# A change to a kernel

A Trainium2 kernel in Tile for eight cores. Each change is traced through the code before it is run; then its result is given, and at the end why.

## The inputs

From the reference program:

~~~python
kernel_name = 'mk_adj_resnorm_d2_adj_128_c4e846'
def setup_float32(seed: int = 0):
    np.random.seed(seed)
    _w = jnp.asarray
    def _rec_inputs():
        import jax
        import jax.numpy as jnp
        _gk = jax.random.key(0)
        x = -0.0003929 + 0.9999 * jax.random.normal(jax.random.fold_in(_gk, 1), (16, 1024, 128), jnp.float32)
        _a = jax.random.bernoulli(jax.random.fold_in(_gk, 2), 0.015625, (1024, 1024))
        _a = jnp.logical_or(_a, jnp.swapaxes(_a, -1, -2))
        _a = jnp.logical_or(_a, jnp.eye(1024, dtype=bool))
        _af = _a.astype(jnp.float32)
        _af = _af * jax.random.uniform(jax.random.fold_in(_gk, 3), (1024, 1024), jnp.float32, 0.05, 0.00012207)
        adj = _af
        return x, adj
    x, adj = _rec_inputs()
    def _L0_gnn_setup():
        import jax, jax.numpy as jnp
        import numpy as np
        key = jax.random.key(0)
        k1, k2, k3, k4 = jax.random.split(key, 4)
        B, N, F_in, F_out = (16, 8192, 128, 128)
        x = jax.random.normal(k1, (B, N, F_in), dtype=jnp.float32)
        adj = jax.random.uniform(k2, (N, N), dtype=jnp.float32) / N
        stdv = 1.0 / np.sqrt(F_in)
        weight = jax.random.uniform(k3, (F_in, F_out), dtype=jnp.float32, minval=-stdv, maxval=stdv)
        bias = jax.random.uniform(k4, (F_out,), dtype=jnp.float32, minval=-stdv, maxval=stdv)
        return {'x': x, 'adj': adj, 'weight': weight, 'bias': bias}
    _L0_gnn_all = _L0_gnn_setup()
    _L0_gnn_in = {k: v for k, v in _L0_gnn_all.items() if k in ('weight', 'bias', )}
    del _L0_gnn_all
    def _L1_gnn_setup():
        import jax, jax.numpy as jnp
        import numpy as np
        B, N, D = (32, 1024, 128)
        TIME_STEP = 5
        key = jax.random.key(0)
        ks = jax.random.split(key, 12)
        s2 = 1.0 / np.sqrt(2 * D)
        s1 = 1.0 / np.sqrt(D)
        return {'input': jax.random.normal(ks[0], (B, N, D), jnp.float32), 'in_matrix': jax.random.uniform(ks[1], (N, N), jnp.float32), 'out_matrix': jax.random.uniform(ks[2], (N, N), jnp.float32), 'w3_w': jax.random.normal(ks[3], (D, 2 * D), jnp.float32) * s2, 'w3_b': jnp.zeros((D,), jnp.float32), 'u3_w': jax.random.normal(ks[4], (D, D), jnp.float32) * s1, 'u3_b': jnp.zeros((D,), jnp.float32), 'w4_w': jax.random.normal(ks[5], (D, 2 * D), jnp.float32) * s2, 'w4_b': jnp.zeros((D,), jnp.float32), 'w5_w': jax.random.normal(ks[6], (D, 2 * D), jnp.float32) * s2, 'w5_b': jnp.zeros((D,), jnp.float32), 'u5_w': jax.random.normal(ks[7], (D, D), jnp.float32) * s1, 'u5_b': jnp.zeros((D,), jnp.float32), 'time_step': TIME_STEP}
    _L1_gnn_all = _L1_gnn_setup()
    _L1_gnn_in = {k: v for k, v in _L1_gnn_all.items() if k in ('w3_w', 'w3_b', 'u3_w', 'u3_b', 'w4_w', 'w4_b', 'w5_w', 'w5_b', 'u5_w', 'u5_b', )}
    del _L1_gnn_all
    return {
        "x": x,
        "adj": adj,
        "L0_gnn_weight": _L0_gnn_in["weight"],
        "L0_gnn_bias": _L0_gnn_in["bias"],
        "L1_gnn_w3_w": _L1_gnn_in["w3_w"],
        "L1_gnn_w3_b": _L1_gnn_in["w3_b"],
        "L1_gnn_u3_w": _L1_gnn_in["u3_w"],
        "L1_gnn_u3_b": _L1_gnn_in["u3_b"],
        "L1_gnn_w4_w": _L1_gnn_in["w4_w"],
        "L1_gnn_w4_b": _L1_gnn_in["w4_b"],
        "L1_gnn_w5_w": _L1_gnn_in["w5_w"],
        "L1_gnn_w5_b": _L1_gnn_in["w5_b"],
        "L1_gnn_u5_w": _L1_gnn_in["u5_w"],
        "L1_gnn_u5_b": _L1_gnn_in["u5_b"],
    }
def setup_inputs():
    return {k: jnp.asarray(v).astype(jnp.bfloat16) for k, v in setup_float32(0).items()}
~~~

## The kernel

This version passes the check below.

~~~python
import concourse.bass as bass
from concourse import mybir
from concourse.kernels.custom_comms.operand import get_peer_info
from concourse.libnrt import PhysicalAddress, logical_to_physical_core_id
from concourse.masks import make_identity
BF16 = mybir.dt.bfloat16
F32 = mybir.dt.float32
ACTF = mybir.ActivationFunctionType
ALU = mybir.AluOpType
ET = mybir.EngineType
N = 1024
D = 128
KB = 8
STEPS = 5
EPS = 1e-5
def rank_address(arm, rank):
    logical = arm.logical - arm.logical % 8 + rank
    return PhysicalAddress.from_phys(logical_to_physical_core_id(logical, arm.node_id_4), node_id=arm.node_id_4)
def input_shard_spec():
    return {"x": (("core_a", "core_b", "hbm"), None, None)}
def kernel(tc, ins, outs):
    nc = tc.nc
    out = outs[0]
    x = ins["x"]
    with (
        tc.sbuf_pool(name="const", bufs=1) as const,
        tc.sbuf_pool(name="work", bufs=2) as work,
        tc.sbuf_pool(name="state", bufs=1) as state,
        tc.psum_pool(name="pbig", bufs=3) as pbig,
        tc.psum_pool(name="prz", bufs=2) as prz,
        tc.psum_pool(name="phv", bufs=2) as phv,
        tc.psum_pool(name="ptr", bufs=1) as ptr,
    ):
        adjT = [const.tile([128, KB, 512], BF16, name=f"adjT{j}") for j in range(2)]
        xs = [const.tile([128, KB, D], BF16, name=f"x{b}") for b in range(2)]
        def load_adj(i):
            nc.sync.dma_start_transpose(out=adjT[i // 2][:, :, (i % 2) * 256 : (i % 2 + 1) * 256], in_=ins["adj"][i * 256 : (i + 1) * 256, :])
        w0 = const.tile([128, D], BF16, name="w0")
        brow = const.tile([1, D], BF16, name="brow")
        wsb = {}
        for k in ("w3_w", "w4_w", "w5_w", "u3_w", "u5_w"):
            wsb[k] = const.tile([128, 256 if k[0] == "w" else 128], BF16, name=k)
        load_adj(0)
        nc.sync.dma_start(out=xs[0][:], in_=x[0].rearrange("(k p) d -> p k d", p=128))
        load_adj(1)
        nc.scalar.dma_start(out=w0[:], in_=ins["L0_gnn_weight"][:, :])
        nc.scalar.dma_start(out=brow[:], in_=ins["L0_gnn_bias"].rearrange("(o d) -> o d", o=1))
        nc.sync.dma_start(out=xs[1][:], in_=x[1].rearrange("(k p) d -> p k d", p=128))
        load_adj(2)
        load_adj(3)
        for k in ("w3_w", "w4_w", "w5_w", "u3_w", "u5_w"):
            nc.sync.dma_start(out=wsb[k][:], in_=ins["L1_gnn_" + k][:, :])
        bcol = {}
        for k in ("w3_b", "w4_b", "w5_b", "u3_b", "u5_b"):
            t = const.tile([128, 1], BF16, name=k)
            nc.sync.dma_start(out=t[:], in_=ins["L1_gnn_" + k].rearrange("(p o) -> p o", o=1))
            bcol[k] = t
        ident = const.tile([128, 128], BF16, name="ident")
        make_identity(nc, ident[:])
        nident = const.tile([128, 128], BF16, name="nident")
        nc.vector.tensor_scalar(nident[:], ident[:], -1.0, None, op0=ALU.mult)
        ones = const.tile([1, 128], BF16, name="ones")
        nc.vector.memset(ones[:], 1.0)
        brow4 = const.tile([1, 4, D], BF16, name="brow4")
        for i in range(4):
            nc.vector.tensor_copy(brow4[:, i, :], brow[:])
        eps = const.tile([128, 1], F32, name="eps")
        nc.vector.memset(eps[:], EPS)
        neghalf = const.tile([128, 8], F32, name="neghalf")
        nc.vector.memset(neghalf[:], -0.5)
        center = const.tile([128, 128], BF16, name="center")
        nc.vector.tensor_scalar(center[:], ident[:], 1.0 / D, None, op0=ALU.subtract)
        bz = const.tile([128, 1], F32, name="bz")
        nc.gpsimd.tensor_add(bz[:], bcol["w3_b"][:], bcol["u3_b"][:])
        br = const.tile([128, 1], F32, name="br")
        nc.gpsimd.tensor_add(br[:], bcol["w4_b"][:], bcol["u3_b"][:])
        bh = const.tile([128, 1], F32, name="bh")
        nc.gpsimd.tensor_add(bh[:], bcol["w5_b"][:], bcol["u5_b"][:])
        wT = const.tile([128, 5, 128], BF16, name="wT")
        W4T, WDT, W5T, U3T, U5T = [wT[:, i, :] for i in range(5)]
        hN0 = [state.tile([128, KB, D], BF16, name=f"hN0_{b}") for b in range(2)]
        hN = [[state.tile([128, KB, D], BF16, name=f"hN_{b}_{i}") for i in range(2)] for b in range(2)]
        hT0 = [[state.tile([128, 512], BF16, name=f"hT0_{b}_{j}") for j in range(2)] for b in range(2)]
        curN = [hN0[0], hN0[1]]
        curT = [[hT0[b][j] for j in range(2)] for b in range(2)]
        def mm_adj(ps, src, j, ks):
            for k in ks:
                nc.tensor.matmul(ps[:], lhsT=src[:, k, :], rhs=adjT[j][:, k, :], start=(k == 0), stop=(k == KB - 1))
        wz = const.tile([128, 512], BF16, name="wz")
        nc.vector.memset(wz[:], 0.0)
        def warm(n):
            pw = phv.tile([128, 512], F32, name="hv")
            for _ in range(n):
                nc.tensor.matmul(pw[:], lhsT=wz[:, :128], rhs=wz[:], start=True, stop=True)
        mT = [[None, None], [None, None]]
        padj = [[None, None], [None, None]]
        def adj_part(b, j, half, ks=None):
            ks = ks or range(4 * half, 4 * half + 4)
            if ks[0] == 0:
                padj[b][j] = pbig.tile([128, 512], F32, name="big")
            mm_adj(padj[b][j], curN[b], j, ks)
            if ks[-1] == KB - 1:
                mT[b][j] = work.tile([128, 512], BF16, name=f"mT{j}")
                nc.scalar.activation(mT[b][j][:], padj[b][j][:], ACTF.Copy)
        G = {}
        def g1(b, j, lo=0, w=512):
            prz_t = prz.tile([128, 512], F32, name="rz")
            sl = slice(lo, lo + w)
            nc.tensor.matmul(prz_t[:, :w], lhsT=U3T, rhs=curT[b][j][:, sl], start=True, stop=False)
            nc.tensor.matmul(prz_t[:, :w], lhsT=W4T, rhs=mT[b][j][:, sl], start=False, stop=True)
            r = work.tile([128, 512], BF16, name=f"r{j}")
            nc.scalar.activation(r[:, :w], prz_t[:, :w], ACTF.Sigmoid, bias=br[:])
            G[b, j, lo] = dict(rz=prz_t, r=r)
        def g2(b, j, lo=0, w=512):
            g = G[b, j, lo]
            sl = slice(lo, lo + w)
            nc.tensor.matmul(g["rz"][:, :w], lhsT=WDT, rhs=mT[b][j][:, sl], start=False, stop=True, skip_group_check=True)
            z = work.tile([128, 512], BF16, name=f"z{j}")
            rh = work.tile([128, 512], BF16, name=f"rh{j}")
            nc.vector.tensor_mul(rh[:, :w], g["r"][:, :w], curT[b][j][:, sl])
            nc.scalar.activation(z[:, :w], g["rz"][:, :w], ACTF.Sigmoid, bias=bz[:])
            hv = phv.tile([128, 512], F32, name="hv")
            nc.tensor.matmul(hv[:, :w], lhsT=W5T, rhs=mT[b][j][:, sl], start=True, stop=False)
            g.update(z=z, rh=rh, hv=hv)
        def g3(b, j, lo=0, w=512):
            g = G[b, j, lo]
            sl = slice(lo, lo + w)
            nc.tensor.matmul(g["hv"][:, :w], lhsT=U5T, rhs=g["rh"][:, :w], start=False, stop=True)
            hvs = work.tile([128, 512], BF16, name=f"hvs{j}")
            nc.scalar.activation(hvs[:, :w], g["hv"][:, :w], ACTF.Tanh, bias=bh[:])
            d = work.tile([128, 512], BF16, name=f"d{j}")
            nc.vector.tensor_sub(d[:, :w], hvs[:, :w], curT[b][j][:, sl])
            nc.vector.tensor_mul(d[:, :w], g["z"][:, :w], d[:, :w])
            hn = work.tile([128, 512], BF16, name=f"hT_{b}_{j}")
            nc.vector.tensor_add(hn[:, :w], curT[b][j][:, sl], d[:, :w])
            g["hn"] = hn
        def g4(b, j, t):
            nc.sync.dma_start_transpose(out=hN[b][t % 2][:, 4 * j : 4 * j + 4, :], in_=G[b, j, 0]["hn"][:])
            curT[b][j] = G[b, j, 0]["hn"]
            curN[b] = hN[b][t % 2]
        everys = [state.tile([128, 8, 256], BF16, name=f"every{c}") for c in range(8)]
        E = {}
        POOLS = dict(big=pbig, rz=prz, hv=phv, tr=ptr)
        def bank(key, shape=(128, 512)):
            E[key] = POOLS[BANKS[key]].tile(list(shape), F32, name=BANKS[key])
            return E[key]
        def first(p, b, q, what, eng):
            cols = slice(256 * q, 256 * q + 256)
            half = slice(256 * (q % 2), 256 * (q % 2) + 256)
            if what == "s1":
                py = bank(p + "py")
                for k in range(KB):
                    nc.tensor.matmul(py[:, :256], lhsT=xs[b][:, k, :], rhs=adjT[q // 2][:, k, half], start=(k == 0), stop=(k == KB - 1))
            elif what == "yc":
                E[p + "yT"] = state.tile([128, 256], BF16, name=p + "yT")
                if eng == "A":
                    nc.scalar.activation(E[p + "yT"][:], E[p + "py"][:, :256], ACTF.Copy)
                else:
                    nc.vector.tensor_copy(E[p + "yT"][:], E[p + "py"][:, :256])
            elif what == "sa":
                ps = bank(p + "ps", (128, 4, 128))
                nc.tensor.matmul(ps[:, :2, :], lhsT=ident[:], rhs=xs[b][:, 2 * q : 2 * q + 2, :], start=True, stop=False)
            elif what == "sb":
                ps = E[p + "ps"]
                for i in range(2):
                    nc.tensor.matmul(ps[:, i, :], lhsT=E[p + "yT"][:, i * 128 : (i + 1) * 128], rhs=w0[:], start=False, stop=False, skip_group_check=True)
                nc.tensor.matmul(ps[:, :2, :], lhsT=ones[:], rhs=brow4[:, :2, :], start=False, stop=True)
            elif what == "bn":
                E[p + "st"] = state.tile([128, 2, 6], F32, name=p + "st")
                for i in range(2):
                    nc.vector.bn_stats(E[p + "st"][:, i, :], E[p + "ps"][:, i, :])
            elif what == "ag":
                E[p + "ag"] = state.tile([128, 2, 2], F32, name=p + "ag")
                E[p + "rs"] = state.tile([128, 2], F32, name=p + "rs")
                for i in range(2):
                    nc.vector.bn_aggr(E[p + "ag"][:, i, :], E[p + "st"][:, i, :])
            elif what == "sq":
                if eng == "A":
                    nc.scalar.activation(E[p + "rs"][:], E[p + "ag"][:, :, 1], ACTF.Sqrt, bias=eps[:])
                else:
                    nc.gpsimd.tensor_scalar(E[p + "rs"][:], E[p + "ag"][:, :, 1], EPS, None, op0=ALU.add)
                    nc.gpsimd.tensor_tensor(E[p + "rs"][:], E[p + "rs"][:], neghalf[:, :2], op=ALU.pow)
            elif what == "rc":
                nc.vector.reciprocal(E[p + "rs"][:], E[p + "rs"][:])
            elif what == "nb":
                E[p + "nb"] = state.tile([128, 2], F32, name=p + "nb")
                nc.vector.scalar_tensor_tensor(E[p + "nb"][:], E[p + "ag"][:, :, 0], -1.0, E[p + "rs"][:], op0=ALU.mult, op1=ALU.mult)
            elif what in ("n0", "n1"):
                i = int(what[1])
                dst, src = hN0[b][:, 2 * q + i, :], E[p + "ps"][:, i, :]
                scale, bias = E[p + "rs"][:, i : i + 1], E[p + "nb"][:, i : i + 1]
                if eng == "A":
                    nc.scalar.activation(dst, src, ACTF.Identity, bias=bias, scale=scale)
                else:
                    nc.vector.tensor_scalar(dst, src, scale, bias, op0=ALU.mult, op1=ALU.add)
            elif what == "tp":
                E[p + "tr"] = ptr.tile([128, 4, 128], BF16, name="tr")
                for i in range(2):
                    nc.tensor.transpose(E[p + "tr"][:, i, :], hN0[b][:, 2 * q + i, :], ident[:])
            elif what == "tc":
                dst, src = hT0[b][q // 2][:, half], E[p + "tr"][:, :2, :].rearrange("p k d -> p (k d)")
                if eng == "A":
                    nc.scalar.activation(dst, src, ACTF.Copy)
                else:
                    nc.vector.tensor_copy(dst, src)
        def weights(what, eng):
            groups = {
                "1": [
                    [("w4_w", 0, ident), ("w4_w", 1, ident)],
                    [("w3_w", 0, ident), ("w3_w", 1, ident), ("w4_w", 0, nident), ("w4_w", 1, nident)],
                    [("w5_w", 0, ident), ("w5_w", 1, ident)],
                ],
                "2": [[("u3_w", 0, ident)], [("u5_w", 0, ident)]],
            }[what[1]]
            n = len(groups)
            if what[0] == "p":
                pw = bank("pw" + what[1], (128, 4, 128))
                for g, terms in enumerate(groups):
                    for i, (name, h, rhs) in enumerate(terms):
                        nc.tensor.matmul(pw[:, g, :], lhsT=wsb[name][:, 128 * h : 128 * h + 128], rhs=rhs[:], start=(i == 0), stop=(i == len(terms) - 1))
            else:
                dst, src = wT[:, (0 if what[1] == "1" else 3) :, :][:, :n, :], E["pw" + what[1]][:, :n, :]
                if eng == "A":
                    nc.scalar.activation(dst, src, ACTF.Copy)
                else:
                    nc.vector.tensor_copy(dst, src)
        def tail_adj(p, b, j, lo, w, t, parts, i):
            if i == 0:
                E[p + "pb"] = pbig.tile([128, 512], F32, name="big")
            src = hN0[b] if t < 0 else hN[b][t % 2]
            for k in range(KB // parts * i, KB // parts * (i + 1)):
                nc.tensor.matmul(E[p + "pb"][:, :w], lhsT=src[:, k, :], rhs=adjT[j][:, k, lo : lo + w], start=(k == 0), stop=(k == KB - 1))
        def tail_copy(p, b, j, lo, w, eng):
            if w == 512 or (b, j, w) not in E:
                E[(b, j, w)] = mT[b][j] = work.tile([128, 512], BF16, name=f"mT{j}")
            dst, src = mT[b][j][:, lo : lo + w], E[p + "pb"][:, :w]
            if eng == "A":
                nc.scalar.activation(dst, src, ACTF.Copy)
            else:
                nc.vector.tensor_copy(dst, src)
        def tail_gate(p, b, j, lo, w, what, t):
            last = t == STEPS - 1
            sl = slice(lo, lo + w)
            def sb(n):
                return state.tile([128, w], BF16, name=p + n) if last else work.tile([128, 512], BF16, name=f"{n}{j}")
            if what in ("g1", "w5") and p + "h" not in E:
                E[p + "h"], E[p + "m"] = curT[b][j], mT[b][j]
            if what == "g1":
                E[p + "rz"] = prz.tile([128, 512], F32, name="rz")
            h, m = E[p + "h"][:, sl], E[p + "m"][:, sl]
            if what == "g1":
                nc.tensor.matmul(E[p + "rz"][:, :w], lhsT=U3T, rhs=h, start=True, stop=False)
                nc.tensor.matmul(E[p + "rz"][:, :w], lhsT=W4T, rhs=m, start=False, stop=True)
            elif what == "ra":
                E[p + "r"] = sb("r")
                nc.scalar.activation(E[p + "r"][:], E[p + "rz"][:, :w], ACTF.Sigmoid, bias=br[:])
            elif what == "wd":
                nc.tensor.matmul(E[p + "rz"][:, :w], lhsT=WDT, rhs=m, start=False, stop=True, skip_group_check=True)
            elif what == "za":
                E[p + "z"] = sb("z")
                nc.scalar.activation(E[p + "z"][:], E[p + "rz"][:, :w], ACTF.Sigmoid, bias=bz[:])
            elif what == "rh":
                E[p + "rh"] = sb("rh")
                nc.vector.tensor_mul(E[p + "rh"][:], E[p + "r"][:], h)
            elif what == "w5":
                E[p + "hv"] = phv.tile([128, 512], F32, name="hv")
                nc.tensor.matmul(E[p + "hv"][:, :w], lhsT=W5T, rhs=m, start=True, stop=False)
            elif what == "u5":
                nc.tensor.matmul(E[p + "hv"][:, :w], lhsT=U5T, rhs=E[p + "rh"][:], start=False, stop=True)
            elif what == "ta":
                E[p + "hvs"] = sb("hvs")
                nc.scalar.activation(E[p + "hvs"][:], E[p + "hv"][:, :w], ACTF.Tanh, bias=bh[:])
            elif what == "ds":
                E[p + "d"] = sb("d")
                nc.vector.tensor_sub(E[p + "d"][:], E[p + "hvs"][:], h)
            elif what == "dm":
                nc.vector.tensor_mul(E[p + "d"][:], E[p + "z"][:], E[p + "d"][:])
            elif what == "da":
                hn = work.tile([128, 512], BF16, name=f"hT_{b}_{j}")
                nc.vector.tensor_add(hn[:], h, E[p + "d"][:])
                curT[b][j] = hn
        def tail_turn(p, b, j, t, what):
            if what == "tp":
                E[p + "tr"] = ptr.tile([128, 4, 128], BF16, name="tr")
                for i in range(4):
                    nc.tensor.transpose(E[p + "tr"][:, i, :], curT[b][j][:, i * 128 : (i + 1) * 128], ident[:])
            else:
                nc.vector.tensor_copy(hN[b][t % 2][:, 4 * j : 4 * j + 4, :], E[p + "tr"][:])
        def tail_norm(c, g, b, j, lo, off, what):
            p = f"N{c}_"
            every = everys[c]
            src = every[:, 0, :]
            if what == "mm":
                pool = dict(big=pbig, rz=prz, hv=phv, tr=ptr)[NORM_POOLS[c]]
                ps = E[p + "ps"] = pool.tile([128, 4, 128], F32, name=NORM_POOLS[c])
                terms = [(curT[b][j], lo), (hT0[b][j], lo), (E[g + "d"], off)]
                for i in range(2):
                    for n, (t, o) in enumerate(terms):
                        nc.tensor.matmul(ps[:, i, :], lhsT=t[:, o + i : o + 256 : 2], rhs=center[:], start=(n == 0), stop=(n == 2))
                E[p + "ag"] = state.tile([128, 2, 2], F32, name=p + "ag")
                E[p + "rs"] = state.tile([128, 2], F32, name=p + "rs")
                return
            ps, ag, rs = E[p + "ps"], E[p + "ag"], E[p + "rs"]
            if what == "sq":
                sq = work.tile([128, 128], BF16, name="sq")
                nc.scalar.activation(sq[:], ps[:, 0, :], ACTF.Square, scale=D**-0.5, accum_out=ag[:, 0, 1:2])
            elif what == "bn":
                E[p + "st"] = state.tile([128, 6], F32, name=p + "st")
                nc.vector.bn_stats(E[p + "st"][:], ps[:, 1, :])
            elif what == "ag":
                nc.vector.bn_aggr(ag[:, 1, :], E[p + "st"][:])
            elif what == "pa":
                if c < POOL_NORMS:
                    nc.gpsimd.tensor_scalar(rs[:], ag[:, :, 1], EPS, None, op0=ALU.add)
                else:
                    nc.scalar.activation(rs[:], ag[:, :, 1], ACTF.Sqrt, bias=eps[:])
            elif what == "pw":
                if c < POOL_NORMS:
                    nc.gpsimd.tensor_tensor(rs[:], rs[:], neghalf[:, :2], op=ALU.pow)
                else:
                    nc.vector.reciprocal(rs[:], rs[:])
            elif what == "nm":
                nc.vector.tensor_mul(src.rearrange("p (k d) -> p k d", d=D), ps[:, :2, :], rs[:].unsqueeze(2).broadcast_to([128, 2, 128]))
            elif what == "sd":
                rows = slice(512 * j + lo, 512 * j + lo + 256)
                for arm in tc.SwitchCoreId([ET.Pool, ET.SP]):
                    r = arm.logical % 8
                    root = rank_address(arm, 0)
                    if r != 0:
                        to = get_peer_info(arm.pa, root)
                        tcc.remote_dma(every[:, r, :], src, remote_sem=tcc.sems[c], pid=to.peer_pid, routing_id=to.peer_routing_id, dma_engine_mask=to.peer_dma_mask)
                    else:
                        total = sum(get_peer_info(rank_address(arm, q), root).peer_dma_mask.bit_count() for q in range(1, 8))
                        tcc.wait_entry_barrier(synchronizes=[])
                        tcc.wait_inc(tcc.sems[c], total, acquire=[every[:, 1:, :]])
                        o = out.rearrange("(r b) n d -> b r n d", b=2)[b, :, rows, :]
                        nc.sync.dma_start(out=o.rearrange("r (p k) d -> p r (k d)", p=128), in_=every[:])
        GATES = {
            "A0": (0, 0, 0, 512, 3), "A1": (0, 1, 0, 512, 3), "B0": (1, 0, 0, 512, 3), "B1": (1, 1, 0, 512, 3),
            "LA0": (0, 0, 0, 512, 4), "LA1": (0, 1, 0, 512, 4), "LB0": (1, 0, 0, 512, 4),
            "LB10": (1, 1, 0, 256, 4), "LB11": (1, 1, 256, 256, 4),
        }
        for b, n in enumerate("AB"):
            for j in range(2):
                GATES[f"h{n}{j}"] = (b, j, 0, 512, 0)
        PRODUCTS = {
            "Bj0": (1, 0, 0, 512, 2, 2), "Bj1": (1, 1, 0, 512, 2, 2), "Aj0": (0, 0, 0, 512, 3, 2), "Aj1": (0, 1, 0, 512, 3, 2),
            "LBj0": (1, 0, 0, 512, 3, 2), "LBj10": (1, 1, 0, 256, 3, 2), "LBj11": (1, 1, 256, 256, 3, 2),
            "hAj0": (0, 0, 0, 512, -1, 4), "hAj1": (0, 1, 0, 512, -1, 4), "hBj0": (1, 0, 0, 512, -1, 4), "hBj1": (1, 1, 0, 512, -1, 4),
            "gAj0": (0, 0, 0, 512, 0, 2), "gAj1": (0, 1, 0, 512, 0, 2),
        }
        NORMS = [
            ("LA0_", 0, 0, 0, 0), ("LA0_", 0, 0, 256, 256), ("LA1_", 0, 1, 0, 0), ("LA1_", 0, 1, 256, 256),
            ("LB0_", 1, 0, 0, 0), ("LB0_", 1, 0, 256, 256), ("LB10_", 1, 1, 0, 0), ("LB11_", 1, 1, 256, 0),
        ]
        NORM_POOLS = ["tr", "big", "tr", "big", "hv", "big", "big", "big"]
        POOL_NORMS = 6
        def tail_op(name, eng, pend):
            p, what = name.rsplit("_", 1) if "_" in name else ("", name)
            if what == "tbl":
                nc.scalar.activation(scr[:], eps[:], ACTF.Sigmoid if pend is None else ACTF.Sqrt)
            elif not p:
                weights(what, eng)
            elif p[0] == "s":
                first(p + "_", int(p[1]), int(p[2]), what, eng)
            elif p == "B1p":
                tail_turn(p, pend[0], pend[1], pend[2], what)
            elif p[0] == "N":
                tail_norm(int(p[1:]), *NORMS[int(p[1:])], what)
            elif p in PRODUCTS:
                b, j, lo, w, t, parts = PRODUCTS[p]
                if what == "mc":
                    tail_copy(p + "_", b, j, lo, w, eng)
                else:
                    tail_adj(p + "_", b, j, lo, w, t, parts, int(what[1]))
            elif what in ("tp", "tc"):
                b, j, lo, w, t = GATES[p]
                tail_turn(p + "_", b, j, t, what)
            else:
                b, j, lo, w, t = GATES[p]
                tail_gate(p + "_", b, j, lo, w, what, t)
        BANKS = {
            "s00_py": "rz", "s00_ps": "hv", "s01_py": "hv", "s01_ps": "rz", "s02_py": "big", "s02_ps": "rz", "s03_py": "big", "s03_ps": "rz",
            "s10_py": "big", "s10_ps": "big", "s11_py": "big", "s11_ps": "rz", "s12_py": "big", "s12_ps": "hv", "s13_py": "hv", "s13_ps": "rz", "pw1":
            "hv", "pw2": "rz",
        }
        HEAD = """
            s00_s1:P s01_sa:P s00_sa:P s00_yc:A s00_sb:P s02_sa:P s01_s1:P s00_bn:V s00_ag:V s00_sq:A s00_rc:V s01_yc:A s11_s1:P s00_nb:V s00_n0:V
            s01_sb:P s11_yc:A s10_s1:P s01_bn:V s01_ag:V s01_sq:A s12_s1:P s01_rc:V s01_nb:V s01_n0:A s02_s1:P s12_yc:A s01_n1:A s10_yc:A s01_tp:P
            s03_sa:P s02_yc:A s03_s1:P s01_tc:A s02_sb:P s03_yc:A s10_sa:P s10_sb:P s02_bn:V s00_n1:A s03_sb:P s13_s1:P s02_ag:V s03_bn:V s02_sq:A
            s02_rc:V s03_ag:V s02_nb:V s10_bn:V s03_sq:A s00_tp:P s12_sa:P s13_yc:A s12_sb:P s10_ag:V s02_n1:A hAj0_a0:P s03_rc:V s03_nb:V s00_tc:A
            s03_n1:V hAj0_a1:P s02_n0:A s12_bn:V s10_sq:A hAj0_a2:P s03_n0:V s10_rc:V p2:P s03_tp:P s10_nb:V hAj1_a0:P c2:A s10_n0:V s12_ag:V s10_n1:A
            s11_sa:P s11_sb:P s12_sq:G s03_tc:A hBj0_a0:P s11_bn:V s10_tp:P hAj0_a3:P s11_ag:V s12_nb:V s11_sq:A s12_n0:V p1:P tbl:A s10_tc:V s11_rc:V
            s02_tp:P s11_nb:V s13_sa:P s13_sb:P hAj1_a1:P s13_bn:V hAj0_mc:A hAj1_a2:P s13_ag:V s02_tc:A c1:V s13_sq:G hAj1_a3:P s12_n1:A s11_n0:A
            hA0_w5:P s11_n1:A s12_tp:P hBj1_a0:P s13_nb:V s12_tc:V s13_n1:V hA0_g1:P hAj1_mc:V hBj0_a1:P hA0_ra:A hBj0_a2:P hA0_rh:V s11_tp:P hA1_w5:P
            s11_tc:V hA0_u5:P s13_n0:V hA0_wd:P hA0_ta:A hBj1_a1:P hA0_za:A hBj1_a2:P hA0_ds:V hBj1_a3:P hA0_dm:V s13_tp:P hA1_g1:P hBj1_mc:V
            hBj0_a3:P s13_tc:V hA1_ra:A hA0_da:V hB1_g1:P hBj0_mc:A hA1_rh:V hA1_wd:P hB1_w5:P hA1_za:A hA1_u5:P hA0_tp:P hA1_ta:A hB0_g1:P hA0_tc:V
            gAj1_a0:P hA1_ds:V hB0_ra:A hA1_dm:V hB1_ra:A hA1_da:V gAj0_a0:P hB1_rh:V hB0_rh:V hA1_tp:P hB1_u5:P hA1_tc:V hB0_w5:P hB1_ta:A hB0_u5:P
            hB0_wd:P hB0_ta:A gAj0_a1:P hB1_ds:V hB0_za:A hB0_ds:V gAj1_a1:P gAj0_mc:A hB0_dm:V hB0_da:V hB1_wd:P gAj1_mc:V hB0_tp:P hB1_za:A hB0_tc:V
            hB1_dm:V hB1_da:V
        """.split()
        TAIL = """
            A0_g1:P A0_w5:P A0_ra:A A1_g1:P A1_w5:P A0_rh:V A1_ra:A A0_wd:P A0_u5:P A0_za:A Bj0_a0:P A1_rh:V A0_ta:A A1_u5:P A0_ds:V B1p_tp:P A1_ta:A
            A1_wd:P A0_dm:V Bj1_a0:P B1p_tc:V A1_za:A A1_ds:V A1_dm:V Bj0_a1:P A0_da:V A1_da:V A0_tp:P Bj0_mc:A Bj1_a1:P A0_tc:V Aj0_a0:P Bj1_mc:V
            A1_tp:P B0_g1:P A1_tc:V B1_g1:P B0_ra:A Aj0_a1:P B1_ra:A B0_rh:V B1_rh:V B0_w5:P Aj0_mc:A B0_u5:P B0_wd:P B0_ta:A Aj1_a0:P B0_za:A B0_ds:V
            B1_w5:P B0_dm:V LA0_g1:P B0_da:V B1_u5:P LA0_ra:A B1_wd:P Aj1_a1:P B1_ta:A LA0_rh:V B1_za:A B1_ds:V LA0_w5:P Aj1_mc:V LA0_u5:P B0_tp:P
            LA0_ta:A LA0_wd:P B1_dm:V LA1_g1:P B0_tc:V LA0_za:A B1_da:V LBj0_a0:P LA0_ds:V LA1_ra:A LA0_dm:V LA1_rh:V B1_tp:P LA1_w5:P B1_tc:V
            LA1_u5:P LBj0_a1:P LA1_ta:A LA1_ds:V N0_mm:P LBj0_mc:A LA1_wd:P N0_bn:V N1_mm:P N0_sq:A N0_ag:V LA1_za:A LB0_g1:P N0_pa:G N1_bn:V N0_pw:G
            N1_sq:A N1_ag:V LB0_w5:P LA1_dm:V LB0_ra:A LBj10_a0:P N1_pa:G N0_nm:V N1_pw:G N3_mm:P LB0_rh:V N2_mm:P N3_bn:V N3_sq:A N0_sd:G N1_nm:V
            LB0_u5:P N2_sq:A LB0_wd:P N2_bn:V LB0_ta:A LBj11_a0:P N2_ag:V N3_ag:V N2_pa:G LB0_za:A LBj10_a1:P N1_sd:G LB0_ds:V N2_pw:G LBj11_a1:P
            LB0_dm:V LBj10_mc:V N3_pa:G N4_mm:P N2_nm:V N3_pw:G LB10_g1:P LBj11_mc:V N4_sq:A N5_mm:P N4_bn:V LB10_ra:A N2_sd:G N3_nm:V LB11_g1:P
            N5_sq:A LB10_w5:P N4_ag:V LB10_rh:V LB11_ra:A N4_pa:G N5_bn:V LB10_u5:P N4_pw:G N5_ag:V LB11_wd:P LB11_rh:V LB10_ta:A LB10_wd:P N3_sd:G
            LB11_za:A N4_nm:V N5_pa:G LB10_za:A LB10_ds:V LB11_w5:P N5_pw:G LB11_u5:P LB10_dm:V LB11_ta:A N6_mm:P N4_sd:G N5_nm:V tbl:A LB11_ds:V
            LB11_dm:V N6_bn:V N7_mm:P N6_ag:V N5_sd:G N6_sq:A N7_bn:V N6_pa:A N7_sq:A N7_ag:V N6_pw:V N7_pa:A N6_nm:V N7_pw:V N6_sd:G N7_nm:V N7_sd:G
        """.split()
        scr = const.tile([128, 1], F32, name="scr")
        pend = None
        with tc.manual_schedule(engines={ET.PE}):
            warm(11)
            with tc.manual_schedule(engines={ET.Activation, ET.DVE}):
                nc.scalar.activation(scr[:], eps[:], ACTF.Sqrt)
                for op in HEAD:
                    tail_op(*op.split(":"), pend)
            for b in range(2):
                curN[b] = hN[b][0]
            G[1, 1, 0] = dict(hn=curT[1][1])
            g4(1, 1, 0)
            ahead = False
            for ph in range(2, 2 * STEPS - 4):
                t, Y = ph // 2, ph % 2
                X = 1 - Y
                if not ahead:
                    g1(Y, 0)
                adj_part(X, 0, 0)
                g2(Y, 0)
                g3(Y, 0)
                g4(Y, 0, t)
                g1(Y, 1)
                adj_part(X, 1, 0)
                g2(Y, 1)
                adj_part(X, 0, 1)
                g3(Y, 1)
                adj_part(X, 1, 1, range(4, 7))
                ahead = ph < 2 * STEPS - 5
                if ahead:
                    g1(X, 0)
                adj_part(X, 1, 1, range(7, 8))
                if ahead:
                    g4(Y, 1, t)
                pend = (Y, 1, t)
        curT[1][1] = G[1, 1, 0]["hn"]
        with (
            tc.collective(replica_groups=[list(range(8))], shared_outs=[e[:] for e in everys], sems=8) as tcc,
            tc.manual_schedule(engines={ET.PE, ET.Activation, ET.DVE, ET.Pool}),
        ):
            for op in TAIL:
                tail_op(*op.split(":"), pend)
~~~

## The check

Each version is built for the chip and then run in the instruction-level simulator with its race detector on. The run must end, and the outputs must be finite and agree with the reference within bounds. A version can fail by a data race, a semaphore race, a deadlock, NaN or inf, wrong values, a read of memory that it has not written, or a refusal by the build. The simulator fills memory that was never written with NaN and refuses most reads of bytes that still belong to an earlier tile. Tile gives a tile its slot at its first write; tiles of one tag take their slots in the order in which the code first writes them, while other ready work may be reordered; a deadlock over slots is found when the kernel is built.

## Change 1, to the kernel above

~~~diff
--- before.py
+++ after.py
@@ -36,7 +36,8 @@
         def load_adj(i):
             nc.sync.dma_start_transpose(out=adjT[i // 2][:, :, (i % 2) * 256 : (i % 2 + 1) * 256], in_=ins["adj"][i * 256 : (i + 1) * 256, :])
         w0 = const.tile([128, D], BF16, name="w0")
-        brow = const.tile([1, D], BF16, name="brow")
+        bias0 = const.tile([128, D], BF16, name="bias0")
+        xb = [const.tile([128, KB, D], BF16, name=f"xb{b}") for b in range(2)]
         wsb = {}
         for k in ("w3_w", "w4_w", "w5_w", "u3_w", "u5_w"):
             wsb[k] = const.tile([128, 256 if k[0] == "w" else 128], BF16, name=k)
@@ -44,7 +45,7 @@
         nc.sync.dma_start(out=xs[0][:], in_=x[0].rearrange("(k p) d -> p k d", p=128))
         load_adj(1)
         nc.scalar.dma_start(out=w0[:], in_=ins["L0_gnn_weight"][:, :])
-        nc.scalar.dma_start(out=brow[:], in_=ins["L0_gnn_bias"].rearrange("(o d) -> o d", o=1))
+        nc.scalar.dma_start(out=bias0[:], in_=ins["L0_gnn_bias"].rearrange("(o d) -> o d", o=1).broadcast_to([128, D]))
         nc.sync.dma_start(out=xs[1][:], in_=x[1].rearrange("(k p) d -> p k d", p=128))
         load_adj(2)
         load_adj(3)
@@ -59,11 +60,6 @@
         make_identity(nc, ident[:])
         nident = const.tile([128, 128], BF16, name="nident")
         nc.vector.tensor_scalar(nident[:], ident[:], -1.0, None, op0=ALU.mult)
-        ones = const.tile([1, 128], BF16, name="ones")
-        nc.vector.memset(ones[:], 1.0)
-        brow4 = const.tile([1, 4, D], BF16, name="brow4")
-        for i in range(4):
-            nc.vector.tensor_copy(brow4[:, i, :], brow[:])
         eps = const.tile([128, 1], F32, name="eps")
         nc.vector.memset(eps[:], EPS)
         neghalf = const.tile([128, 8], F32, name="neghalf")
@@ -157,14 +153,13 @@
                     nc.scalar.activation(E[p + "yT"][:], E[p + "py"][:, :256], ACTF.Copy)
                 else:
                     nc.vector.tensor_copy(E[p + "yT"][:], E[p + "py"][:, :256])
-            elif what == "sa":
+            elif what == "xb":
+                nc.gpsimd.tensor_add(xb[b][:, 2 * q : 2 * q + 2, :], xs[b][:, 2 * q : 2 * q + 2, :], bias0[:].unsqueeze(1).broadcast_to([128, 2, D]))
+            elif what == "sb":
                 ps = bank(p + "ps", (128, 4, 128))
-                nc.tensor.matmul(ps[:, :2, :], lhsT=ident[:], rhs=xs[b][:, 2 * q : 2 * q + 2, :], start=True, stop=False)
-            elif what == "sb":
-                ps = E[p + "ps"]
                 for i in range(2):
-                    nc.tensor.matmul(ps[:, i, :], lhsT=E[p + "yT"][:, i * 128 : (i + 1) * 128], rhs=w0[:], start=False, stop=False, skip_group_check=True)
-                nc.tensor.matmul(ps[:, :2, :], lhsT=ones[:], rhs=brow4[:, :2, :], start=False, stop=True)
+                    nc.tensor.matmul(ps[:, i, :], lhsT=E[p + "yT"][:, i * 128 : (i + 1) * 128], rhs=w0[:], start=(i == 0), stop=False, skip_group_check=True)
+                nc.tensor.matmul(ps[:, :2, :], lhsT=ident[:], rhs=xb[b][:, 2 * q : 2 * q + 2, :], start=False, stop=True, skip_group_check=True)
             elif what == "bn":
                 E[p + "st"] = state.tile([128, 2, 6], F32, name=p + "st")
                 for i in range(2):
@@ -343,6 +338,7 @@
         for b, n in enumerate("AB"):
             for j in range(2):
                 GATES[f"h{n}{j}"] = (b, j, 0, 512, 0)
+        DMA_TURNED = ("hA0", "hA1", "hB0", "hB1", "A0", "A1")
         PRODUCTS = {
             "Bj0": (1, 0, 0, 512, 2, 2), "Bj1": (1, 1, 0, 512, 2, 2), "Aj0": (0, 0, 0, 512, 3, 2), "Aj1": (0, 1, 0, 512, 3, 2),
             "LBj0": (1, 0, 0, 512, 3, 2), "LBj10": (1, 1, 0, 256, 3, 2), "LBj11": (1, 1, 256, 256, 3, 2),
@@ -353,8 +349,8 @@
             ("LA0_", 0, 0, 0, 0), ("LA0_", 0, 0, 256, 256), ("LA1_", 0, 1, 0, 0), ("LA1_", 0, 1, 256, 256),
             ("LB0_", 1, 0, 0, 0), ("LB0_", 1, 0, 256, 256), ("LB10_", 1, 1, 0, 0), ("LB11_", 1, 1, 256, 0),
         ]
-        NORM_POOLS = ["tr", "big", "tr", "big", "hv", "big", "big", "big"]
-        POOL_NORMS = 6
+        NORM_POOLS = ["tr", "hv", "tr", "big", "big", "big", "big", "big"]
+        POOL_NORMS = 8
         def tail_op(name, eng, pend):
             p, what = name.rsplit("_", 1) if "_" in name else ("", name)
             if what == "tbl":
@@ -364,7 +360,7 @@
             elif p[0] == "s":
                 first(p + "_", int(p[1]), int(p[2]), what, eng)
             elif p == "B1p":
-                tail_turn(p, pend[0], pend[1], pend[2], what)
+                nc.sync.dma_start_transpose(out=hN[1][pend[2] % 2][:, 4:8, :], in_=curT[1][1][:])
             elif p[0] == "N":
                 tail_norm(int(p[1:]), *NORMS[int(p[1:])], what)
             elif p in PRODUCTS:
@@ -375,43 +371,46 @@
                     tail_adj(p + "_", b, j, lo, w, t, parts, int(what[1]))
             elif what in ("tp", "tc"):
                 b, j, lo, w, t = GATES[p]
+                if p in DMA_TURNED:
+                    nc.sync.dma_start_transpose(out=hN[b][t % 2][:, 4 * j : 4 * j + 4, :], in_=curT[b][j][:])
+                    return
                 tail_turn(p + "_", b, j, t, what)
             else:
                 b, j, lo, w, t = GATES[p]
                 tail_gate(p + "_", b, j, lo, w, what, t)
         BANKS = {
-            "s00_py": "rz", "s00_ps": "hv", "s01_py": "hv", "s01_ps": "rz", "s02_py": "big", "s02_ps": "rz", "s03_py": "big", "s03_ps": "rz",
-            "s10_py": "big", "s10_ps": "big", "s11_py": "big", "s11_ps": "rz", "s12_py": "big", "s12_ps": "hv", "s13_py": "hv", "s13_ps": "rz", "pw1":
-            "hv", "pw2": "rz",
+            "s00_py": "rz", "s00_ps": "big", "s01_py": "hv", "s01_ps": "rz", "s02_py": "rz", "s02_ps": "rz", "s03_py": "big", "s03_ps": "hv",
+            "s10_py": "rz", "s10_ps": "big", "s11_py": "big", "s11_ps": "hv", "s12_py": "hv", "s12_ps": "rz", "s13_py": "big", "s13_ps": "big", "pw1":
+            "big", "pw2": "rz",
         }
         HEAD = """
-            s00_s1:P s01_sa:P s00_sa:P s00_yc:A s00_sb:P s02_sa:P s01_s1:P s00_bn:V s00_ag:V s00_sq:A s00_rc:V s01_yc:A s11_s1:P s00_nb:V s00_n0:V
-            s01_sb:P s11_yc:A s10_s1:P s01_bn:V s01_ag:V s01_sq:A s12_s1:P s01_rc:V s01_nb:V s01_n0:A s02_s1:P s12_yc:A s01_n1:A s10_yc:A s01_tp:P
-            s03_sa:P s02_yc:A s03_s1:P s01_tc:A s02_sb:P s03_yc:A s10_sa:P s10_sb:P s02_bn:V s00_n1:A s03_sb:P s13_s1:P s02_ag:V s03_bn:V s02_sq:A
-            s02_rc:V s03_ag:V s02_nb:V s10_bn:V s03_sq:A s00_tp:P s12_sa:P s13_yc:A s12_sb:P s10_ag:V s02_n1:A hAj0_a0:P s03_rc:V s03_nb:V s00_tc:A
-            s03_n1:V hAj0_a1:P s02_n0:A s12_bn:V s10_sq:A hAj0_a2:P s03_n0:V s10_rc:V p2:P s03_tp:P s10_nb:V hAj1_a0:P c2:A s10_n0:V s12_ag:V s10_n1:A
-            s11_sa:P s11_sb:P s12_sq:G s03_tc:A hBj0_a0:P s11_bn:V s10_tp:P hAj0_a3:P s11_ag:V s12_nb:V s11_sq:A s12_n0:V p1:P tbl:A s10_tc:V s11_rc:V
-            s02_tp:P s11_nb:V s13_sa:P s13_sb:P hAj1_a1:P s13_bn:V hAj0_mc:A hAj1_a2:P s13_ag:V s02_tc:A c1:V s13_sq:G hAj1_a3:P s12_n1:A s11_n0:A
-            hA0_w5:P s11_n1:A s12_tp:P hBj1_a0:P s13_nb:V s12_tc:V s13_n1:V hA0_g1:P hAj1_mc:V hBj0_a1:P hA0_ra:A hBj0_a2:P hA0_rh:V s11_tp:P hA1_w5:P
-            s11_tc:V hA0_u5:P s13_n0:V hA0_wd:P hA0_ta:A hBj1_a1:P hA0_za:A hBj1_a2:P hA0_ds:V hBj1_a3:P hA0_dm:V s13_tp:P hA1_g1:P hBj1_mc:V
-            hBj0_a3:P s13_tc:V hA1_ra:A hA0_da:V hB1_g1:P hBj0_mc:A hA1_rh:V hA1_wd:P hB1_w5:P hA1_za:A hA1_u5:P hA0_tp:P hA1_ta:A hB0_g1:P hA0_tc:V
-            gAj1_a0:P hA1_ds:V hB0_ra:A hA1_dm:V hB1_ra:A hA1_da:V gAj0_a0:P hB1_rh:V hB0_rh:V hA1_tp:P hB1_u5:P hA1_tc:V hB0_w5:P hB1_ta:A hB0_u5:P
-            hB0_wd:P hB0_ta:A gAj0_a1:P hB1_ds:V hB0_za:A hB0_ds:V gAj1_a1:P gAj0_mc:A hB0_dm:V hB0_da:V hB1_wd:P gAj1_mc:V hB0_tp:P hB1_za:A hB0_tc:V
-            hB1_dm:V hB1_da:V
+            s00_s1:P s02_xb:G s00_yc:V s00_xb:G s01_s1:P s03_xb:G s00_sb:P s01_yc:A s00_bn:V s11_s1:P s10_xb:G s00_ag:V s01_xb:G s00_sq:A s10_s1:P
+            s00_rc:V s12_xb:G s00_nb:V s11_xb:G s02_s1:P s13_xb:G s10_yc:A s00_n0:A s00_n1:A s10_sb:P s02_yc:V s00_tp:P s01_sb:P s10_bn:V s00_tc:A
+            s02_sb:P s03_s1:P s10_ag:V s01_bn:V s10_sq:A s01_ag:V s10_rc:V s12_s1:P s10_nb:V s02_bn:V s10_n0:A s11_yc:A s02_ag:V s02_sq:A s11_sb:P
+            s01_sq:A s13_s1:P s10_n1:A s11_bn:V s03_yc:A s01_rc:V s12_yc:A s02_rc:V s02_nb:V s10_tp:P s02_n1:V s03_sb:P s13_yc:A s10_tc:V p1:P
+            s02_n0:A s03_bn:V hAj0_a0:P s11_ag:V s01_nb:V s11_sq:A s01_n1:V s01_n0:A s02_tp:P hAj1_a0:P s11_rc:V s02_tc:A s11_nb:V s11_n1:V s11_n0:A
+            hAj0_a1:P s03_ag:V c1:V hAj1_a1:P s03_sq:A tbl:A s03_rc:V hAj0_a2:P s03_nb:V s03_n1:V s12_sb:P s03_n0:V hAj1_a2:P s12_bn:V s01_tp:P p2:P
+            s12_ag:V hAj0_a3:P s01_tc:A s12_sq:G hAj1_a3:P hAj0_mc:A s03_tp:P s13_sb:P c2:A s12_nb:V s12_n1:V hBj1_a0:P s12_n0:V hBj1_a1:P s03_tc:V
+            hAj1_mc:V hA0_g1:P s13_bn:V hA0_w5:P hA0_ra:A s12_tp:P s13_ag:V hA1_g1:P s13_sq:G s12_tc:A hA0_rh:V hA1_w5:P hA1_ra:A s11_tp:P hA0_wd:P
+            hA0_u5:P s11_tc:A hA1_rh:V hA1_wd:P hA0_za:A hBj0_a0:P s13_nb:V s13_n1:V hA0_ta:A hBj0_a1:P s13_n0:V hA1_za:A hBj0_a2:P hA0_ds:V hA1_u5:P
+            hA0_dm:V hBj0_a3:P hA1_ta:A hA0_da:V s13_tp:P hBj1_a2:P hBj0_mc:A hA1_ds:V hBj1_a3:P hA1_dm:V hB0_g1:P hA1_da:V hA0_tc:S hBj1_mc:A
+            s13_tc:V hB0_w5:P hB0_ra:A hB1_w5:P hB1_g1:P hB0_rh:V hB0_wd:P hA1_tc:S hB1_ra:A hB0_u5:P gAj0_a0:P hB0_ta:A hB1_rh:V hB0_za:A hB0_ds:V
+            gAj0_a1:P hB0_dm:V hB0_da:V hB1_wd:P gAj0_mc:A hB1_u5:P gAj1_a0:P hB1_ta:A hB1_za:A hB1_ds:V hB0_tc:S gAj1_a1:P hB1_dm:V hB1_da:V
+            gAj1_mc:A
         """.split()
         TAIL = """
-            A0_g1:P A0_w5:P A0_ra:A A1_g1:P A1_w5:P A0_rh:V A1_ra:A A0_wd:P A0_u5:P A0_za:A Bj0_a0:P A1_rh:V A0_ta:A A1_u5:P A0_ds:V B1p_tp:P A1_ta:A
-            A1_wd:P A0_dm:V Bj1_a0:P B1p_tc:V A1_za:A A1_ds:V A1_dm:V Bj0_a1:P A0_da:V A1_da:V A0_tp:P Bj0_mc:A Bj1_a1:P A0_tc:V Aj0_a0:P Bj1_mc:V
-            A1_tp:P B0_g1:P A1_tc:V B1_g1:P B0_ra:A Aj0_a1:P B1_ra:A B0_rh:V B1_rh:V B0_w5:P Aj0_mc:A B0_u5:P B0_wd:P B0_ta:A Aj1_a0:P B0_za:A B0_ds:V
-            B1_w5:P B0_dm:V LA0_g1:P B0_da:V B1_u5:P LA0_ra:A B1_wd:P Aj1_a1:P B1_ta:A LA0_rh:V B1_za:A B1_ds:V LA0_w5:P Aj1_mc:V LA0_u5:P B0_tp:P
-            LA0_ta:A LA0_wd:P B1_dm:V LA1_g1:P B0_tc:V LA0_za:A B1_da:V LBj0_a0:P LA0_ds:V LA1_ra:A LA0_dm:V LA1_rh:V B1_tp:P LA1_w5:P B1_tc:V
-            LA1_u5:P LBj0_a1:P LA1_ta:A LA1_ds:V N0_mm:P LBj0_mc:A LA1_wd:P N0_bn:V N1_mm:P N0_sq:A N0_ag:V LA1_za:A LB0_g1:P N0_pa:G N1_bn:V N0_pw:G
-            N1_sq:A N1_ag:V LB0_w5:P LA1_dm:V LB0_ra:A LBj10_a0:P N1_pa:G N0_nm:V N1_pw:G N3_mm:P LB0_rh:V N2_mm:P N3_bn:V N3_sq:A N0_sd:G N1_nm:V
-            LB0_u5:P N2_sq:A LB0_wd:P N2_bn:V LB0_ta:A LBj11_a0:P N2_ag:V N3_ag:V N2_pa:G LB0_za:A LBj10_a1:P N1_sd:G LB0_ds:V N2_pw:G LBj11_a1:P
-            LB0_dm:V LBj10_mc:V N3_pa:G N4_mm:P N2_nm:V N3_pw:G LB10_g1:P LBj11_mc:V N4_sq:A N5_mm:P N4_bn:V LB10_ra:A N2_sd:G N3_nm:V LB11_g1:P
-            N5_sq:A LB10_w5:P N4_ag:V LB10_rh:V LB11_ra:A N4_pa:G N5_bn:V LB10_u5:P N4_pw:G N5_ag:V LB11_wd:P LB11_rh:V LB10_ta:A LB10_wd:P N3_sd:G
-            LB11_za:A N4_nm:V N5_pa:G LB10_za:A LB10_ds:V LB11_w5:P N5_pw:G LB11_u5:P LB10_dm:V LB11_ta:A N6_mm:P N4_sd:G N5_nm:V tbl:A LB11_ds:V
-            LB11_dm:V N6_bn:V N7_mm:P N6_ag:V N5_sd:G N6_sq:A N7_bn:V N6_pa:A N7_sq:A N7_ag:V N6_pw:V N7_pa:A N6_nm:V N7_pw:V N6_sd:G N7_nm:V N7_sd:G
+            A0_g1:P A0_w5:P A0_ra:A A1_g1:P A1_w5:P A0_rh:V A1_ra:A A0_wd:P A0_u5:P A0_za:A A1_rh:V A1_wd:P Bj0_a0:P B1p_tc:S A0_ta:A A1_za:A A0_ds:V
+            A1_u5:P Bj1_a0:P A0_dm:V A1_ta:A A0_da:V A1_ds:V Bj0_a1:P A1_dm:V A1_da:V Bj1_a1:P A0_tc:S Bj0_mc:A B0_g1:P Bj1_mc:V A1_tc:S Aj0_a0:P
+            B0_ra:A B0_rh:V B1_w5:P Aj0_a1:P B1_g1:P Aj0_mc:A B0_w5:P B1_ra:A B0_u5:P B0_wd:P B0_ta:A Aj1_a0:P B1_rh:V B0_za:A B0_ds:V B1_u5:P B0_dm:V
+            LA0_g1:P B1_ta:A B0_da:V B1_wd:P LA0_ra:A Aj1_a1:P B1_ds:V B1_za:A LA0_rh:V LA0_w5:P Aj1_mc:A B1_dm:V LA0_u5:P B0_tp:P B1_da:V LA0_ta:A
+            LA0_wd:P B0_tc:V LA1_g1:P LA0_za:A LA0_ds:V LBj0_a0:P LA1_ra:A LA0_dm:V LA1_rh:V B1_tp:P LA1_w5:P B1_tc:V LA1_u5:P LA1_wd:P LA1_ta:A
+            LBj0_a1:P LA1_za:A LA1_ds:V N0_mm:P LA1_dm:V LBj0_mc:A N1_mm:P N0_bn:V N0_sq:A LB0_g1:P N0_ag:V N1_bn:V N1_sq:A N0_pa:G N1_ag:V LB0_w5:P
+            N0_pw:G LB0_ra:A LBj10_a0:P N1_pa:G N3_mm:P N0_nm:V N1_pw:G LB0_rh:V N2_mm:P N3_sq:A N3_bn:V N0_sd:G LB0_u5:P N1_nm:V N2_sq:A LB0_wd:P
+            N2_bn:V LB0_ta:A LBj10_a1:P N2_ag:V N3_ag:V N2_pa:G LB0_za:A LBj11_a0:P LB0_ds:V N2_pw:G LBj10_mc:V LBj11_a1:P LB0_dm:V N1_sd:G LB10_g1:P
+            N2_nm:V N3_pa:G N4_mm:P LBj11_mc:V N3_pw:G LB10_ra:A LB10_w5:P N4_bn:V N4_sq:A LB11_g1:P LB10_rh:V N2_sd:G LB10_wd:P N3_nm:V LB11_ra:A
+            LB10_u5:P N4_ag:V LB10_ta:A N5_mm:P N4_pa:G LB10_za:A N4_pw:G LB10_ds:V LB11_w5:P N5_bn:V N5_sq:A LB11_wd:P LB10_dm:V N3_sd:G N4_nm:V
+            LB11_za:A N6_mm:P N5_ag:V LB11_rh:V N5_pa:G LB11_u5:P N5_pw:G N6_bn:V N6_sq:A LB11_ta:A N6_ag:V N4_sd:G N5_nm:V N6_pa:G LB11_ds:V N6_pw:G
+            LB11_dm:V N7_mm:P N5_sd:G N6_nm:V N7_bn:V N7_sq:A N7_ag:V N7_pa:G N6_sd:G N7_pw:G N7_nm:V N7_sd:G
         """.split()
         scr = const.tile([128, 1], F32, name="scr")
         pend = None
@@ -426,32 +425,34 @@
             G[1, 1, 0] = dict(hn=curT[1][1])
             g4(1, 1, 0)
             ahead = False
-            for ph in range(2, 2 * STEPS - 4):
-                t, Y = ph // 2, ph % 2
-                X = 1 - Y
-                if not ahead:
-                    g1(Y, 0)
-                adj_part(X, 0, 0)
-                g2(Y, 0)
-                g3(Y, 0)
-                g4(Y, 0, t)
-                g1(Y, 1)
-                adj_part(X, 1, 0)
-                g2(Y, 1)
-                adj_part(X, 0, 1)
-                g3(Y, 1)
-                adj_part(X, 1, 1, range(4, 7))
-                ahead = ph < 2 * STEPS - 5
-                if ahead:
-                    g1(X, 0)
-                adj_part(X, 1, 1, range(7, 8))
-                if ahead:
-                    g4(Y, 1, t)
-                pend = (Y, 1, t)
+            with tc.manual_schedule(engines={ET.DVE}):
+                for ph in range(2, 2 * STEPS - 4):
+                    t, Y = ph // 2, ph % 2
+                    X = 1 - Y
+                    if not ahead:
+                        g1(Y, 0)
+                    adj_part(X, 0, 0)
+                    g2(Y, 0)
+                    g3(Y, 0)
+                    g4(Y, 0, t)
+                    g1(Y, 1)
+                    adj_part(X, 1, 0)
+                    g2(Y, 1)
+                    adj_part(X, 0, 1)
+                    g3(Y, 1)
+                    adj_part(X, 1, 1, range(4, 7))
+                    ahead = ph < 2 * STEPS - 5
+                    if ahead:
+                        g1(X, 0)
+                    adj_part(X, 1, 1, range(7, 8))
+                    if ahead:
+                        g4(Y, 1, t)
+                    pend = (Y, 1, t)
         curT[1][1] = G[1, 1, 0]["hn"]
-        with (
-            tc.collective(replica_groups=[list(range(8))], shared_outs=[e[:] for e in everys], sems=8) as tcc,
-            tc.manual_schedule(engines={ET.PE, ET.Activation, ET.DVE, ET.Pool}),
-        ):
-            for op in TAIL:
+        cut = 1 + max(i for i, op in enumerate(TAIL) if op.split(":")[1] == "S")
+        with tc.manual_schedule(engines={ET.PE, ET.Activation, ET.DVE, ET.Pool}):
+            for op in TAIL[:cut]:
                 tail_op(*op.split(":"), pend)
+            with tc.collective(replica_groups=[list(range(8))], shared_outs=[e[:] for e in everys], sems=8) as tcc:
+                for op in TAIL[cut:]:
+                    tail_op(*op.split(":"), pend)
~~~

### Trace

1. Diff, in order.
 - `brow` becomes `bias0` [128,128] plus `xb[0..1]` [128,8,128]. The bias DMA now broadcasts over 128 partitions.
 - `ones` and `brow4` go.
 - `first`: `sa` goes, a GpSimd `xb` add arrives, and `sb` opens its own accumulation group.
 - `DMA_TURNED` and `B1p` use `dma_start_transpose` in place of PE transpose plus copy.
 - `NORM_POOLS`, `POOL_NORMS = 8` and `BANKS` change. HEAD and TAIL are reordered.
 - The phase loop gains manual DVE order.
 - TAIL is cut after the last `:S` op, and the collective opens there.

2. Removed names. `ones` and `brow4` were read only in the old `sb`, and `brow` only by `brow4`. The new HEAD has no `sa`. All eight `xb` ops are listed, each before its `sb`: `s00_xb` before `s00_sb`, `s01_xb` before `s01_sb`, `s13_xb` before `s13_sb`. Every s-op also keeps s1, yc, sb, bn, ag, sq, nb, n0, n1, tp and tc; `rc` is missing only for s12 and s13, whose `sq:G` uses pow and needs none.

3. `xb` legality. GpSimd reads `xs` and `bias0` and writes `xb`, all SBUF bf16, shape [128,2,128]. No PSUM operand occurs. The bias DMA reads DRAM with a repeated source, and the Trainium skill's DMA page says a source may repeat. `bias0` is written whole before any add. `xb` holds x plus bias rounded to bf16, a relative step near 2^-9 before a normalisation whose result `hN0` is stored in bf16 anyway. That is small noise, not a wrong value.

4. Does `sb` accumulate correctly? With i=0, `start=True` writes ps[:,0,:]. By the Trainium skill's PSUM page that clears the bits of the whole 2 KiB bank on the quadrants written, all four with M=128. With i=1, `start=False` on ps[:,1,:] finds clear bits and overwrites. The identity matmul over `ps[:, :2, :]` then finds both column blocks set and adds xb. Columns 256–511 are never read. The sum is y·w0 + x + bias, as before.

5. PSUM slots in HEAD (big 3, rz 2, hv 2, tr 1), walked in listed order.
 - rz: s00_py, freed by `s00_yc`; s10_py and s02_py fill both, freed by `s10_yc` and `s02_yc`; s01_ps and s02_ps fill both, freed by `s02_n0` and `s01_n0`; s12_ps and pw2, freed by `c2` and `s12_n0`, before `hA0_g1` and `hA1_g1`.
 - big: s00_ps and s11_py; `s00_n1` frees one; s10_ps; s03_py makes three; `s11_yc` frees one; s13_py makes three; `s10_n1`, `s03_yc` and `s13_yc` leave zero. Then pw1, hAj0 and hAj1 make three; `c1` and `hAj0_mc` leave one; s13_ps and hBj1 make three; `hAj1_mc` frees one before `hBj0_a0`.
 - hv: s01_py is freed; s12_py and s11_ps; `s12_yc` frees one before s03_ps; `s11_n0` and `s03_n0` leave zero before `hA0_w5`.
 - tr: order is s00, s10, s02, s01, s03, s12, s11, s13, each `tc` before the next `tp`.
 No allocation depends on a reader listed later.

6. HEAD data. `hAj0_a0` (k 0,1) follows s00_n0/n1; `a1` follows s01's pair, `a2` s02's, `a3` s03's. `hBj1_a1` follows s11_n0; `hBj0_a3` follows s13_n0. `hA0_g1` follows s00_tc, s01_tc, `c1`, `c2` and `hAj0_mc`. `hB1_g1` follows s12_tc and s13_tc. `hB1_w5` precedes `hB1_g1`, but `what in ("g1", "w5")` records h and m from `curT[1][1]` and the mT that `hBj1_mc` already made. Each `ra` precedes its `wd`, so the reset gate is read before WDT accumulates.

7. DMA turns. `hA0_tc:S` comes after `hA0_da` and fills hN[0][0][:,0:4]; `hA1_tc:S` fills 4:8. `gAj0_a0` and `a1` read those halves afterwards. `hB0_tc:S` fills hN[1][0][:,0:4], and `g4(1,1,0)` fills the rest. Can two transposes corrupt each other? All are issued from `nc.sync`, one stream, so the Trainium skill's two-stream fault does not apply. Source [128,512] and destination [128,4,128] match `g4`.

8. Loop, ph 2..5. Manual DVE follows code order: rh in `g2`, then sub, mul and add in `g3`. ph=2: rz holds `g1(0,0)` until z in `g2`, then `g1(0,1)`, then `g1(1,0)`, at most two. big holds padj[1][0] and padj[1][1], two of three. ph=5: `ahead` is False, so `g4(1,1,2)` is skipped and pend=(1,1,2). `B1p_tc:S` writes hN[1][0][:,4:8] from `curT[1][1]`, assigned from G just after the loop, before `Bj0_a1` reads it.

9. TAIL slots.
 - Before the cut: rz A0, A1, then B0; hv A0, A1; both A0, A1 pairs are freed by za and ta, before `B0_g1`. big Bj0, Bj1; `Bj0_mc` and `Bj1_mc` free them.
 - Later: hv B1 and B0; `B0_ta` and `B1_ta` precede `LA0_w5`. `N1_mm` takes hv and `LB0_w5` the second; `N1_nm` and `LB0_ta` precede `LB10_w5`.
 - big: LBj10, N3, LBj11 make three; `LBj10_mc` frees one before `N4_mm`; `LBj11_mc` and `N3_nm` precede `N5_mm`; `N4_nm` precedes `N6_mm`; `N5_nm` precedes `N7_mm`.
 - tr: `B1_tc` before `N0_mm`, and `N0_nm` before `N2_mm`.
 - Work tags: LBj0's mT0 reuses Bj0's slot after `B0_wd`; LBj10's mT1 reuses Bj1's after `B1_wd`.

10. Norms. N1 uses LA0_d after `LA0_dm`; N3 follows `LA1_dm`; N6 follows `LB10_dm`; N7 follows `LB11_dm`. Each `sq` and `ag` precedes its `pa`, so both variances exist. N6 and N7 take add and pow on GpSimd over SBUF fp32 with `neghalf[:, :2]`; variance plus 1e-5 is positive, so pow gives no NaN.

11. Cut. The last `:S` is `A1_tc`, and every `nm` and `sd` comes after it, so `tcc` is bound before use and `everys` is untouched earlier. Semaphore c is still used once per norm, with the same `total`. Could peers' writes collide with local transposes? The transposes precede `tc.collective` in code, and Tile serialises transposes against remote sends. Collective entry and exit now fall inside `manual_schedule` with Pool in it. How the builder treats that is not printed; the visible Pool order has no op before the cut that needs a later one.

12. SBUF grows by about 4 KiB per partition, far from the limit. The riskiest access is the i=1 matmul of `sb` with `start=False` on columns that no start of its own covered; the bank-wide clear of the i=0 matmul closes it. The remaining doubt is the nesting of the collective. No failure follows from the printed lines, so a pass is expected.

Verdict before the run: it passes the check (chance of passing: 79 in 100).

### Result

The version passed the check.

## Why change 1 passed

A near version failed with a data race:

~~~text
   bass_rust.RaceCondition: Serialization hazard on a cycle of cores: each core sends the next a remote DMA, all can be in flight at once, and on each core one crossbar transpose can be in flight together with the DMA that arrives and the one it sends.
   core 0 > core 1: I-899 (complete once core 1's semaphore $255 >= 8); core 1's transpose I-962 (complete once core 1's semaphore $119 >= 64)
   core 1 > core 0: I-899 (complete once core 0's semaphore $255 >= 6); core 0's transpose I-962 (complete once core 0's semaphore $119 >= 64)
~~~

From that version to this one:

~~~diff
--- before.py
+++ after.py
@@ -450,8 +450,9 @@
                     pend = (Y, 1, t)
         curT[1][1] = G[1, 1, 0]["hn"]
-        with (
-            tc.collective(replica_groups=[list(range(8))], shared_outs=[e[:] for e in everys], sems=8) as tcc,
-            tc.manual_schedule(engines={ET.PE, ET.Activation, ET.DVE, ET.Pool}),
-        ):
-            for op in TAIL:
+        cut = 1 + max(i for i, op in enumerate(TAIL) if op.split(":")[1] == "S")
+        with tc.manual_schedule(engines={ET.PE, ET.Activation, ET.DVE, ET.Pool}):
+            for op in TAIL[:cut]:
                 tail_op(*op.split(":"), pend)
+            with tc.collective(replica_groups=[list(range(8))], shared_outs=[e[:] for e in everys], sems=8) as tcc:
+                for op in TAIL[cut:]:
+                    tail_op(*op.split(":"), pend)
~~~

The weakest place is the three `:S` ops of TAIL, `B1p_tc`, `A0_tc` and `A1_tc`, which became `dma_start_transpose`, next to the collective's remote traffic. The rule is on the Trainium skill's page on debugging hangs and in the message: a cycle closes when each core writes to the next while, on each, one crossbar transpose can be in flight with the write that arrives and the one it sends.

In the near version `tc.collective` was opened before all of TAIL. Its run reports remote DMA I-899 between cores 0 and 1 in both directions, with transpose I-962 on each. I-899 is likely the collective's entry signal and I-962 one of the three tail transposes; the message names neither source line.

Here `cut = 1 + max(...)` ends the first part at `A1_tc`, and `with tc.collective(` opens after `TAIL[:cut]`. Every DMA transpose is therefore traced before the core's first remote write, and Tile's serialising of transposes against remote sends puts that write behind them. A peer's signal may still arrive during a transpose, but that core is not yet sending, so no cycle closes. The original kernel opened the collective before all of TAIL safely: its tail turned tiles with `nc.tensor.transpose`, and its DMA transposes came earlier.

On a chip. No chip run of this version is shown, and a pass in the simulator leaves that open.

The trace in hindsight. The forecast was right. Step 11 decided it: "The transposes precede `tc.collective` in code". It omits the cycle of cores, and why a peer's signal arriving alone closes no cycle here; step 12 then ranks the `sb` matmul as riskiest instead of this order.

Step 12 is false in "SBUF grows by about 4 KiB per partition": `xb` adds 4096 bytes and `bias0` 256, while `brow`, `ones` and `brow4` free 256, 256 and 1024, a net 2816. Step 3 is false in "a relative step near 2^-9": bf16 spacing is 2^-8 to 2^-7; the conclusion stands.

Step 11's "Tile serialises transposes against remote sends" is too broad as a guard, since the near version still raced. Its doubt about the collective nested in `manual_schedule` is settled by the pass.

To carry over. When a change replaces PE transposes by DMA transposes in a multi-core kernel, check that each core's transposes are ordered before its first remote write, the collective's own entry signals included, so that no cycle of cores can close.
